# A change to a kernel

A Trainium2 kernel in raw Bass. Each change is traced through the code before it is run; then its result is given, and at the end why.

## The inputs

The reference program's inputs, by name, type and shape:

~~~text
L0_attn_a_x: float32 [2, 2048, 128]
L0_attn_a_Wq: float32 [128, 128]
L0_attn_a_bq: float32 [128]
L0_attn_a_Wk: float32 [128, 128]
L0_attn_a_bk: float32 [128]
L0_attn_a_Wv: float32 [128, 128]
L0_attn_a_bv: float32 [128]
L0_attn_a_Wo: float32 [128, 128]
L0_attn_a_bo: float32 [128]
L0_attn_b_W_up: float32 [128, 128]
L0_attn_b_W_v: float32 [128, 128]
L0_attn_b_W_proj: float32 [128, 128]
L0_attn_b_identity: float32 [128]
L0_attn_b_W_scan_raw: float32 [128, 128]
L0_ffn_Wg: float32 [128, 16]
L0_ffn_w1: float32 [16, 128, 512]
L0_ffn_w2: float32 [16, 512, 128]
~~~

## The kernel

This version passes the check below. Parts that the changes do not touch are left out, as marked.

~~~python
import concourse.bass as bass
from concourse import mybir
from contextlib import ExitStack
fp32 = mybir.dt.float32
bf16 = mybir.dt.bfloat16
i32 = mybir.dt.int32
ALU = mybir.AluOpType
ACT = mybir.ActivationFunctionType
AX = mybir.AxisListType
P = 128
B, T, D = 2, 2048, 128
N = B * T
H = 16
HD = D // H
# ... lines 15 to 17 left out
LEAST = -3e38
NEWTON = (15 / 8, -10 / 8, 3 / 8)
class Steps:
    def __init__(self, engine, semaphore, base=0):
        self.engine, self.semaphore, self.base, self.n = engine, semaphore, base, 0
    def then(self, instruction):
        self.n += 1
        instruction.then_inc(self.semaphore, 1)
        self.engine.wait_ge(self.semaphore, self.base + self.n)
# ... lines 27 to 44 left out
def project(nc, c, x, Wq, bq, Wk, bk, Wv, bv, Wo, bo, Wscan, q_parts, k_parts):
# ... lines 46 to 49 left out
    with ExitStack() as cx:
        def sb(name, shape, dt=fp32):
            return cx.enter_context(nc.sbuf_tensor(name, shape, dt))
        def ps(name, shape=(P, CH)):
            return cx.enter_context(nc.psum_tensor(name, list(shape), fp32))
        sem = stage_semaphores(nc, cx, "project_")
# ... lines 56 to 68 left out
        squares = sb("squares", [P, D])
# ... lines 70 to 73 left out
        psV = [ps(f"psV{u}") for u in range(2)]
        x_loaded = [sem(f"x_loaded{b}") for b in range(B)]
        w_loaded, b_loaded, made = sem("w_loaded"), sem("b_loaded"), sem("made")
# ... lines 77 to 79 left out
        xT_in_psum, xT_copied, v_in_psum, v_done, full_done = (
            sem(n) for n in ("xT_in_psum", "xT_copied", "v_in_psum", "v_done", "full_done"))
# ... lines 82 to 88 left out
        def _(sp):
# ... lines 90 to 97 left out
            sp.dma_start(bv_rows[:], bv.rearrange("(a d) -> a d", a=1).broadcast_to([P, D])).then_inc(b_loaded, 16)
            sp.dma_start(c.bo_rows[:], bo.rearrange("(a d) -> a d", a=1).broadcast_to([P, D])).then_inc(b_loaded, 16)
# ... lines 100 to 109 left out
        def _(pool):
            for t, value in ((c.ident, 0.0), (c.ident_b, 0.0), (c.mask_b, 0.0), (c.mask, 0.0), (c.select, 0.0),
                             (ones, 1.0)):
                nc.gpsimd.memset(t[:], value).then_inc(made, 1)
            pool.wait_ge(made, 6)
            for m in (c.ident, c.ident_b):
                nc.gpsimd.affine_select(out=m[:], in_=m[:], compare_op=ALU.not_equal, fill=1.0, base=0,
                                        pattern=[[-1, P]], channel_multiplier=1).then_inc(made, 1)
            nc.gpsimd.affine_select(out=c.mask_b[:], in_=c.mask_b[:], compare_op=ALU.is_ge, fill=MASKED, base=0,
                                    pattern=[[-1, P]], channel_multiplier=1).then_inc(made, 1)
            nc.gpsimd.affine_select(out=c.mask[:, 3 * P:], in_=c.mask[:, 3 * P:], compare_op=ALU.is_ge,
                                    fill=MASKED, base=0, pattern=[[-1, P]], channel_multiplier=1).then_inc(made, 1)
            for g in range(4):
                pool.wait_ge(made, 10 + g)
                nc.gpsimd.affine_select(out=c.select[:], in_=c.select[:], compare_op=ALU.not_equal, fill=1.0,
                                        base=-32 * g, pattern=[[-1, HD + 1]], channel_multiplier=1).then_inc(made, 1)
            def normalise(ch, u):
# ... lines 127 to 132 left out
                nc.gpsimd.tensor_tensor(xn[u][:], centred[u][:], rstd[sl].unsqueeze(2).broadcast_to([P, TC, D]),
                                        ALU.mult).then_inc(xn_ready, 1)
# ... lines 135 to 145 left out
        def _(dve):
# ... lines 147 to 164 left out
            with dve.Fori(0, NCH // 4) as it:
                for k in range(4):
# ... lines 167 to 178 left out
                    dve.wait_ge(v_in_psum, ch + 3)
                    nc.vector.tensor_tensor(c.V[:, :, bass.ds(ch, 1), :, :].rearrange("p h c i d -> p (c i) h d"),
                                            psV[u][:].rearrange("p (i h d) -> p i h d", i=TC, h=H),
                                            bv_rows[:].rearrange("p (h d) -> p h d", h=H).unsqueeze(1)
                                            .broadcast_to([P, TC, H, HD]), ALU.add).then_inc(v_done, 1)
# ... lines 184 to 186 left out
            nc.vector.tensor_scalar(c.S[:, 0, :], c.S_nat[:], norm[:, 2:3], None, ALU.mult).then_inc(norm_dve, 1)
            dve.wait_ge(norm_pe, 2)
            nc.vector.tensor_copy(c.S[:, 1, :], psT[0][:, 0:D]).then_inc(norm_dve, 1)
            dve.wait_ge(norm_dve, 3)
        @block.scalar
        def _(act):
# ... lines 193 to 196 left out
            nc.scalar.activation(squares[:], c.S_nat[:], ACT.Square, accum_out=norm[:, 0:1]).then_inc(norm_act, 1)
# ... lines 198 to 204 left out
            with act.Fori(0, NCH // 4) as it:
                for k in range(4):
                    ch, u = it * 4 + k, k % 2
                    act.wait_ge(xT_in_psum, ch + 3)
                    act.wait_ge(v_in_psum, ch + 1)
# ... lines 210 to 219 left out
        def _(pe):
            pe.sem_inc(xT_in_psum, 2)
            pe.sem_inc(v_in_psum, 2)
# ... lines 223 to 225 left out
            pe.wait_ge(made, 8)
# ... lines 227 to 234 left out
            with pe.Fori(0, NCH // 4) as it:
                for k in range(4):
# ... lines 237 to 251 left out
                    last.then_inc(v_in_psum, 1)
            pe.wait_ge(norm_dve, 2)
            pe.wait_ge(xT_copied, NCH + 2)
            nc.tensor.transpose(psT[0][:, 0:D], c.S[:, 0, :], c.ident[:]).then_inc(norm_pe, 1)
def constants(nc, cx, c):
    def sb(name, shape, dt=fp32):
        return cx.enter_context(nc.sbuf_tensor(name, shape, dt))
    c.ident = sb("ident", [P, P])
    c.ident_b = sb("ident_b", [P, P], bf16)
    c.X = sb("X", [P, NT, D])
    c.S = sb("S_pair", [P, 2, D])
def attention_tensors(nc, cx, c):
    def sb(name, shape, dt=fp32):
        return cx.enter_context(nc.sbuf_tensor(name, shape, dt))
# ... lines 266 to 273 left out
def attend(nc, c, q_parts, k_parts, max_dram):
    NH = B * H
    NQ = T // P
    G = 4
# ... lines 278 to 280 left out
    ROWS = P
    MROW = P - 2
    STEPS = [(g, kt) for g in range(G) for kt in range(4 * g + 4)]
    NS = len(STEPS)
# ... lines 285 to 293 left out
    with ExitStack() as cx:
        def sb(name, shape, dt=fp32):
            return cx.enter_context(nc.sbuf_tensor(name, shape, dt))
        def ps(name, shape=(P, 512), dt=fp32):
            return cx.enter_context(nc.psum_tensor(name, list(shape), dt))
        sem = stage_semaphores(nc, cx, "attend_")
# ... lines 300 to 327 left out
        ones_loaded, made, zeroed, v_staged = sem("ones_loaded"), sem("made"), sem("zeroed"), sem("v_staged")
# ... lines 329 to 347 left out
        def wait(engine, semaphore, value):
            if not isinstance(value, int) or value > 0:
                engine.wait_ge(semaphore, value)
# ... lines 351 to 358 left out
        def _(sp):
            def load(s, j, r):
                rows, cols = bass.ds(s % H * HD, HD), bass.ds(s // H * T, T)
# ... lines 362 to 387 left out
            sp.wait_ge(made, FILLED)
# ... lines 389 to 400 left out
        def _(pool):
            n = 0
            for t, value in [(t, 0.0) for t in Vp] + [(t, LEAST) for t in chunk_max] + [(probs0, 0.0), (ones_row, 1.0)]:
                nc.gpsimd.memset(t[:], value).then_inc(made, 1)
                n += 1
            pool.wait_ge(made, n)
            for t in Vp:
                nc.gpsimd.memset(t[:, :, HD:HD + 1], 1.0).then_inc(made, 1)
            nc.gpsimd.memset(b_tile[:], NEWTON[1])
            nc.gpsimd.tensor_scalar(a_ident[:], c.ident[:], NEWTON[0], None, ALU.mult).then_inc(made, 1)
            pool.wait_ge(made, n + R + 1)
            assert (n, n + R + 1) == (FILLED, MADE)
            nc.gpsimd.tensor_tensor(c.X[:], c.X[:], c.bo_rows[:].unsqueeze(1).broadcast_to([P, NT, D]), ALU.add)
            def section(s, j, r, exp, nxt):
                if nxt:
                    h, b = (s + 1) % H, (s + 1) // H
                    wait(pool, pv_done, (s - 1) * NBATCH + 1)
                    nc.gpsimd.tensor_copy(Vp[(r + 1) % R][:, :, 0:HD], c.V[:, bass.ds(h, 1), bass.ds(b * 4, 4), :, :]
                                          .rearrange("p h c i d -> p (h c i) d")).then_inc(v_staged, 1)
                if exp:
                    pool.wait_ge(misc_read, reads(s, "A") + 1)
                    nc.gpsimd.tensor_tensor(A_b[:], A[:], b_tile[:], ALU.mult).then_inc(newton_pool, 1)
                    pool.wait_ge(newton_pool, s * 2 + 1)
                    nc.gpsimd.tensor_tensor(Z[:], A_b[:], a_ident[:], ALU.add).then_inc(newton_pool, 1)
            sections(pool, section)
        @block.vector
        def _(dve):
# ... lines 428 to 430 left out
            dve.wait_ge(made, MADE)
            def negate_maxima(s, r, f):
                half = neg_max_b[r][:, f]
                nc.vector.tensor_reduce(neg_max[r][:, f, :], chunk_max[r][:, f * NQ // 2:(f + 1) * NQ // 2, :],
                                        axis=AX.X, op=ALU.max, negate=True).then_inc(neg_max_steps, 1)
# ... lines 436 to 440 left out
            def normalise(s):
                dve.wait_ge(combined, s * G)
# ... lines 443 to 447 left out
            def newton(s):
                dve.wait_ge(newton_mm, s * 3 + 2)
                dve.wait_ge(newton_pool, s * 2 + 2)
                nc.vector.scalar_tensor_tensor(out=Y[:], in0=newton_ps[:, 0:D], scalar=NEWTON[2], in1=Z[:],
                                               op0=ALU.mult, op1=ALU.add).then_inc(misc_read, 1)
            def section(s, j, r, exp, nxt):
                first = isinstance(s, int) and s <= 0
                r1 = (r + 1) % R
                for k, (i, ck) in enumerate(MAXES if nxt else []):
                    dve.wait_ge(max_scored, (s + 1) * NS + (k + 1))
                    scores, out = ps_max[(k + r1) % R], chunk_max[r1][:, i, ck:ck + 1]
                    if ck < i // 4:
                        nc.vector.tensor_reduce(out, scores[:], axis=AX.X, op=ALU.max).then_inc(max_reduced, 1)
                    else:
                        w = (i % 4 + 1) * P
                        dve.sem_inc(diagonals, 1)
                        nc.vector.tensor_tensor_reduce(out=scores[:, 0:w], in0=scores[:, 0:w], in1=c.mask[:, 4 * P - w:],
                                                       scale=1.0, scalar=LEAST, op0=ALU.add, op1=ALU.max,
# ... lines 466 to 483 left out
        def _(act):
            act.wait_ge(made, FILLED)
            def copy_rows(s, j, r, f):
                act.wait_ge(rows_in_psum, s * 2 + (f + 1))
                wait(act, max_rows_stored[f], s * 16)
                nc.scalar.activation(max_rows[f][:], rows_ps, ACT.Copy).then_inc(misc_read, 1)
            def copy_group(s, g):
                batches = s * NBATCH + (GROUP_END[g] + 1)
                act.wait_ge(pv_done, batches)
                wait(act, combined, s * G + (g - 1))
                nc.scalar.activation(O_sb[g % 2][:], ps_o[:], ACT.Copy).then_inc(o_copied, 1)
            def section(s, j, r, exp, nxt):
# ... lines 496 to 499 left out
                for n in range(NBATCH):
                    wait(act, pv_done, s * NBATCH + (1 - NBATCH if n == 0 else n - 3 if n <= 3 else n - 2))
                    for q in range(4):
# ... lines 503 to 507 left out
                        nc.scalar.activation(dst, ps_s[(k + r) % R][:, q0:], ACT.Exp, scale=SCALE).then_inc(exp_done, 1)
# ... lines 509 to 527 left out
        def _(pe):
            pe.wait_ge(made, MADE)
            def score(s, j, r, k):
# ... lines 531 to 538 left out
                wait(pe, exp_done, s * NS + (k - 2))
# ... lines 540 to 546 left out
            def score_for_max(s, j, r, k):
# ... lines 548 to 551 left out
                wait(pe, max_reduced, s * NS + (k - 2))
                nc.tensor.matmul(ps_max[(k + r) % R][:, 0:w], Q[r][0:MROW, i * P:(i + 1) * P],
                                 K[r][0:MROW, ck * QW:ck * QW + w], start=True, stop=True).then_inc(max_scored, 1)
            def products(s, r, n):
# ... lines 556 to 559 left out
                if STEPS[4 * n][1] == 0:
                    wait(pe, o_copied, s * G + g)
# ... lines 562 to 568 left out
            def combine(s, g):
                pe.wait_ge(o_copied, s * G + (g + 1))
# ... lines 571 to 578 left out
            def between(s, j, r, n, exp, nxt):
                first = isinstance(s, int) and s == 0
                j1, r1 = following(j, r)
                def misc(name):
                    wait(pe, misc_read, reads(s, name, nxt))
# ... lines 584 to 611 left out
                if n == 6:
                    nc.tensor.matmul(newton_ps[:, 0:D], c.S[:, 1, :], Y[:], start=True, stop=True)
                    nc.tensor.matmul(newton_ps[:, D:], Y[:], c.S[:, 1, :], start=True, stop=True).then_inc(newton_mm, 1)
# ... lines 615 to 630 left out
def project_out(nc, c):
    TC = 4
    NCH = NT // TC
    with ExitStack() as cx:
        sem = stage_semaphores(nc, cx, "project_out_")
# ... lines 636 to 670 left out
        def _(dve):
            for ch in range(NCH):
                dve.wait_ge(y_in_psum, ch + 1)
                x = c.X[:, ch * TC:(ch + 1) * TC, :].rearrange("p i d -> p (i d)")
                nc.vector.tensor_tensor(x, psY[ch % 2][:], x, ALU.add).then_inc(y_done, 1)
            dve.wait_ge(y_done, NCH)
E_ = 16
F = 512
CAP = (N + E_ - 1) // E_
ROW = D + 2
def moe(nc, c, name, Wg, w1, w2, dispatched, routed):
    J = NT
# ... lines 683 to 688 left out
    with ExitStack() as cx:
        def sb(n, shape, dt=fp32):
            return cx.enter_context(nc.sbuf_tensor(f"{name}_{n}", shape, dt))
        def ps(n, shape):
            return cx.enter_context(nc.psum_tensor(f"{name}_{n}", shape, fp32))
        sem = stage_semaphores(nc, cx, f"{name}_")
        X = c.X
# ... lines 696 to 701 left out
        rows = sb("rows", [P, J, ROW])
        best = sb("best", [P, J])
        work = sb("work", [P, J, E_])
        expd = sb("expd", [P, J, E_])
# ... lines 706 to 710 left out
        earlier = [sb(f"earlier{h}", [P, E_, (h + 1) * JH]) for h in range(2)]
# ... lines 712 to 730 left out
        wg_loaded, made, blanked, blank_made = (sem(n) for n in ("wg_loaded", "made", "blanked", "blank_made"))
# ... lines 732 to 760 left out
        def _(pool):
            nc.gpsimd.memset(blank[:], 0.0).then_inc(blank_made, 1)
            for t in restart:
                nc.gpsimd.memset(t[:], 1.0).then_inc(made, 1)
            nc.gpsimd.memset(up_to[:], 1.0).then_inc(made, 1)
            nc.gpsimd.memset(ones[:], 1.0).then_inc(made, 1)
            nc.gpsimd.memset(onehot[:, 0, :], 0.0).then_inc(made, 1)
            nc.gpsimd.iota(weight[:], pattern=[[0, J], [-1, E_]], base=E_, channel_multiplier=0,
                           allow_small_or_imprecise_dtypes=True).then_inc(made, 1)
            nc.gpsimd.iota(token[:], pattern=[[P, J]], base=0, channel_multiplier=1,
                           allow_small_or_imprecise_dtypes=True).then_inc(made, 1)
            pool.wait_ge(blank_made, 1)
            pool.wait_ge(made, 7)
            nc.gpsimd.iota(blank[:, :, D:D + 1], pattern=[[1, J]], base=N, channel_multiplier=J,
                           allow_small_or_imprecise_dtypes=True).then_inc(blank_made, 1)
            for t in restart:
                nc.gpsimd.memset(t[:, :, 0:1], 0.0).then_inc(made, 1)
            nc.gpsimd.affine_select(out=up_to[:], in_=up_to[:], compare_op=ALU.is_ge, fill=0.0, base=0,
                                    pattern=[[1, P]], channel_multiplier=-1).then_inc(made, 1)
            pool.wait_ge(blanked, 32)
            for half in range(2):
                pool.wait_ge(rows_copied, (half + 1) * NCH // 2)
                pool.wait_ge(slots_ready, 3 * (half + 1))
                for j in range(half * JH, (half + 1) * JH):
                    pool.indirect_dma_start(dispatched, bass.IndirectOffsetOnAxis(ap=slot_i[:, j:j + 1], axis=0),
                                            rows[:, j, :], None).then_inc(scattered, 16)
# ... lines 787 to 795 left out
        def _(dve):
            steps = Steps(dve, steps_done)
            for j in range(J):
                nc.vector.bn_stats(st[:, j:j + 1, :], X[:, j:j + 1, :]).then_inc(stats, 1)
# ... lines 800 to 803 left out
            def normalise(half):
                for ch in range(half * NCH // 2, (half + 1) * NCH // 2):
# ... lines 806 to 808 left out
                    for i in range(TC):
                        j = ch * TC + i
                        nc.vector.tensor_scalar(xs[ch % 4][:, i, :], X[:, j, :], mean[:, j:j + 1], rstd[:, j:j + 1],
                                                ALU.subtract, ALU.mult).then_inc(xs_ready, 1)
            def route(half):
# ... lines 814 to 819 left out
                nc.vector.tensor_tensor(expd[:, tiles], logits[half], best_b, ALU.subtract).then_inc(slots_ready, 1)
# ... lines 821 to 833 left out
                loc1, valid, first_slot, slot, trash, diff, dest, total = (small[:, k, tiles] for k in range(8))
                steps.then(nc.vector.tensor_reduce(loc1, place[:, tiles], axis=AX.X, op=ALU.add))
                nc.vector.tensor_scalar(valid, loc1, float(CAP), None, ALU.is_le)
                nc.vector.tensor_scalar(trash, token[:, tiles], float(N), None, ALU.add)
                steps.then(nc.vector.tensor_scalar(first_slot, rank[:, tiles], -float(CAP), float(E_ * CAP - 1), ALU.mult,
                                                   ALU.add))
                steps.then(nc.vector.tensor_tensor(slot, first_slot, loc1, ALU.add))
                steps.then(nc.vector.tensor_tensor(diff, slot, trash, ALU.subtract))
                steps.then(nc.vector.tensor_tensor(slot, diff, valid, ALU.mult))
                steps.then(nc.vector.tensor_tensor(dest, slot, trash, ALU.add))
                nc.vector.tensor_copy(slot_i[:, tiles], dest).then_inc(slots_ready, 1)
                nc.vector.tensor_copy(rows[:, tiles, D], token[:, tiles])
                dve.wait_ge(exp_done, half + 1)
                steps.then(nc.vector.tensor_reduce(total, work[:, tiles], axis=AX.X, op=ALU.add))
                nc.vector.reciprocal(rows[:, tiles, D + 1], total).then_inc(slots_ready, 1)
                assert steps.n == 5 + (half + 1) * HALF_STEPS
            dve.wait_ge(made, 10)
# ... lines 851 to 854 left out
            for e in range(E_):
# ... lines 856 to 864 left out
                for s in range(S2):
                    nc.vector.tensor_scalar(y[u][:, s, :], psY[u][:, s * D:(s + 1) * D],
                                            d_sb[:, e * S2 + s, D + 1:D + 2], None, ALU.mult).then_inc(y_done, 1)
        @block.scalar
        def _(act):
            act.wait_ge(steps_done, 4)
            nc.scalar.activation(std[:], var[:], ACT.Sqrt).then_inc(std_done, 1)
            def copy_tokens(ch):
# ... lines 873 to 876 left out
                nc.scalar.activation(rows[:, ch * TC:(ch + 1) * TC, 0:D], xs[ch % 4][:], ACT.Copy)\
                  .then_inc(rows_copied, 1)
            def copy_totals(half):
                tiles = slice(half * JH, (half + 1) * JH)
# ... lines 881 to 886 left out
                nc.scalar.activation(work[:, tiles], expd[:, tiles], ACT.Exp).then_inc(exp_done, 1)
# ... lines 888 to 909 left out
        def _(pe):
# ... lines 911 to 925 left out
            def count(half):
                mine = slice(half * JH * E_, (half + 1) * JH * E_)
# ... lines 928 to 932 left out
            pe.wait_ge(made, 10)
# ... lines 934 to 979 left out
LANES = 4
W_LANE = D // LANES
SC = 4
CW = N // SC // P
SHIFTS = [1 << k for k in range(T.bit_length() - 1)]
PAD = SHIFTS[-1]
RMS_EPS = 1e-8
def scan_tensors(nc, cx, c):
    def sb(name, shape, dt=fp32):
        return cx.enter_context(nc.sbuf_tensor(name, shape, dt))
    c.X2 = c.X[:].rearrange("p (c j) d -> p c j d", c=SC)
    c.q = sb("q", [P, SC, CW, D])
    c.v2 = sb("v2", [P, SC, CW, D])
    c.Wproj_T = sb("Wproj_T", [P, D])
    c.L = [sb(f"L{ch}", [P, CW, D]) for ch in range(SC)]
    c.U = [sb(f"U{u}", [P, CW, D]) for u in range(2)]
    c.UT = [sb(f"UT{u}", [P, CW * P]) for u in range(2)]
def token_rows(t, ch):
    return t.rearrange("(c j p) d -> p c j d", c=SC, j=CW)[:, bass.ds(ch, 1), :, :].rearrange("p c j d -> p (c j) d")
def padded_rows(t, ch, shift=0):
    first = ch // (SC // B) * (PAD + T) + PAD + ch % (SC // B) * (CW * P) - shift
    return t[first:first + CW * P, :].rearrange("(j p) d -> p j d", j=CW)
def scan_inputs(nc, c, routed, W_up, W_v, W_proj, identity, scanned):
    with ExitStack() as cx:
        def sb(name, shape, dt=fp32):
            return cx.enter_context(nc.sbuf_tensor(name, shape, dt))
        def ps(name):
            return cx.enter_context(nc.psum_tensor(name, [P, CW * P], fp32))
        sem = stage_semaphores(nc, cx, "scan_inputs_")
# ... lines 1009 to 1015 left out
        psQ, psV = ps("psQ_b"), ps("psV_b")
# ... lines 1017 to 1022 left out
        xn_ready, xT_in_psum, xT_copied, q_in_psum, v_in_psum, q_copied, v_copied = (
            sem(n) for n in ("xn_ready", "xT_in_psum", "xT_copied", "q_in_psum", "v_in_psum", "q_copied", "v_copied"))
        block = cx.enter_context(nc.Block())
        @block.sync
        def _(sp):
            for ch in range(SC):
                sp.dma_start(c.L[ch][:], token_rows(routed, ch)).then_inc(loaded[ch], 16)
            for m, w in enumerate((W_up, W_v, W_proj)):
                sp.dma_start(W_nat[:, m, :], w).then_inc(w_loaded, 16)
            sp.dma_start(ident_row[:], identity.rearrange("(a d) -> a d", a=1).broadcast_to([P, D]))\
              .then_inc(identity_loaded, 16)
            sp.wait_ge(identity_loaded, 16)
            for t in scanned:
                for b in range(B):
                    pads = t[b * (PAD + T):b * (PAD + T) + PAD, :].rearrange("(p j) d -> p j d", j=PAD // P)
                    sp.dma_start(pads, ident_row[:].unsqueeze(1).broadcast_to([P, PAD // P, D])).then_inc(padded, 16)
# ... lines 1039 to 1044 left out
        def _(pool):
            for ch in range(SC):
                pool.wait_ge(loaded[ch], 16)
                nc.gpsimd.tensor_tensor(c.X2[:, ch], c.X2[:, ch], c.L[ch][:], ALU.add).then_inc(summed, 1)
        @block.vector
        def _(dve):
# ... lines 1051 to 1053 left out
            tiles = c.X
            for ch in range(SC):
                dve.wait_ge(summed, ch + 1)
                for j in range(CW):
                    i = ch * CW + j
# ... lines 1059 to 1064 left out
            def normalise(ch):
                if ch >= 2:
                    dve.wait_ge(xT_in_psum, ch - 1)
                for j in range(CW):
                    i = ch * CW + j
                    last = nc.vector.tensor_scalar(c.U[ch % 2][:, j, :], c.X2[:, ch, j, :], mean[:, i:i + 1],
                                                   rstd[:, i:i + 1], ALU.subtract, ALU.mult)
# ... lines 1072 to 1074 left out
            for ch in range(SC):
                if ch + 2 < SC:
                    normalise(ch + 2)
                dve.wait_ge(v_in_psum, ch + 1)
                nc.vector.tensor_copy(c.v2[:, ch].rearrange("p j d -> p (j d)"), psV[:]).then_inc(v_copied, 1)
            dve.wait_ge(v_copied, SC)
        @block.scalar
        def _(act):
            act.wait_ge(stat_steps, 4)
            nc.scalar.activation(std[:], var[:], ACT.Sqrt).then_inc(std_done, 1)
            def copy_tokens(ch):
                act.wait_ge(xT_in_psum, ch + 1)
                if ch >= 2:
                    act.wait_ge(v_in_psum, ch - 1)
                nc.scalar.activation(c.UT[ch % 2][:], psT[ch % 2][:], ACT.Copy).then_inc(xT_copied, 1)
# ... lines 1090 to 1096 left out
        def _(pe):
# ... lines 1098 to 1102 left out
            def turn(ch):
# ... lines 1104 to 1106 left out
                for j in range(CW):
                    last = nc.tensor.transpose(psT[ch % 2][:, j * P:(j + 1) * P], c.U[ch % 2][:, j, :], c.ident[:])
                last.then_inc(xT_in_psum, 1)
            turn(0)
            for ch in range(SC):
                if ch + 1 < SC:
                    turn(ch + 1)
                pe.wait_ge(xT_copied, ch + 1)
                for m, (dst, read, ready) in enumerate(((psQ, q_copied, q_in_psum), (psV, v_copied, v_in_psum))):
                    if ch >= 1:
                        pe.wait_ge(read, ch)
                    for j in range(CW):
                        last = nc.tensor.matmul(dst[:, j * D:(j + 1) * D], c.UT[ch % 2][:, j * P:(j + 1) * P],
                                                W_T[:, m, :], start=True, stop=True)
                    last.then_inc(ready, 1)
def scan(nc, c, scanned):
    LA, LW, CE = LANES, W_LANE, CW * D
    NS = len(SHIFTS)
    G = NS * SC
    ROWS = CW * LA
    HC = CW // 2
    LAG = 3
    with ExitStack() as cx:
        def sb(name, shape, dt=fp32):
            return cx.enter_context(nc.sbuf_tensor(name, shape, dt))
        def ps(name, width):
            return cx.enter_context(nc.psum_tensor(name, [P, width], fp32))
# ... lines 1134 to 1165 stand in the diff
                section(ch, 0, ch, True)
            with engine.Fori(1, NS) as s:
                for ch in range(SC):
                    section(s * SC + ch, s, ch, True)
            for k in range(LAG):
                section(G + k, NS, k, False)
        def wait(engine, semaphore, value):
            if not isinstance(value, int) or value > 0:
                engine.wait_ge(semaphore, value)
        def reached(g, lag):
            return not isinstance(g, int) or 0 <= g - lag < G
        @block.sync
        def _(sp):
            for ch in range(SC):
                sp.dma_start(c.L[ch][:], padded_rows(scanned[0], ch, SHIFTS[0])).then_inc(l_loaded[ch], 16)
            for s in range(NS - 1):
                for ch in range(SC):
                    sp.wait_ge(x_new, s * SC + ch + 1)
                    sp.dma_start(padded_rows(scanned[(s + 1) % 2], ch), c.q[:, ch]).then_inc(x_stored[ch], 16)
# ... lines 1185 to 1229 stand in the diff
                    dve.wait_ge(best_done, g)
                    nc.vector.tensor_tensor(shifted[:], scores, best[:].unsqueeze(2).broadcast_to([P, LA * CW, LA]),
                                            ALU.subtract).then_inc(shifted_done, 1)
                    dve.wait_ge(exp_done, g)
# ... lines 1234 to 1260 stand in the diff
            def section(g, s, ch, head):
                u, v = ch % 2, 1 - ch % 2
                def copy_z(half):
                    cols = slice(half * CE // 2, (half + 1) * CE // 2)
                    act.wait_ge(zT_in_psum, (g - 2) * 2 + (half + 1))
                    nc.scalar.activation(zT[:, cols], psZT[:, cols], ACT.Copy).then_inc(zT_copied, 1)
                def copy_u(half):
                    cols = slice(half * CE // 2, (half + 1) * CE // 2)
                    act.wait_ge(u_in_psum, g * 2 + (half + 1))
                    nc.scalar.activation(c.UT[u][:, cols], psU[:], ACT.Copy).then_inc(uT_copied, 1)
                if reached(g, 1):
# ... lines 1272 to 1298 stand in the diff
            chunks(act, section)
        @block.tensor
        def _(pe):
# ... lines 1302 to 1309 stand in the diff
                                                is_transpose=True)
                    last.then_inc(sT_in_psum, 1)
                def turn_scores():
                    pe.wait_ge(sT_copied, g)
                    wait(pe, shifted_done, g - 1)
                    nc.tensor.transpose(psS[:, P:2 * P], scores_T[:], c.ident[:]).then_inc(s_in_psum, 1)
                def sum_z(tiles):
                    for j in tiles:
                        for m in range(LA):
                            last = nc.tensor.matmul(psZT[:, j * P:(j + 1) * P], weighted[u][:, j * LA + m, :, :].rearrange("p l d -> p (l d)"), c.ident[:],
                                                    start=m == 0, stop=m == LA - 1, is_transpose=True)
                    if tiles[-1] in (HC - 1, CW - 1):
                        last.then_inc(zT_in_psum, 1)
                def turn_z(half):
                    pe.wait_ge(zT_copied, (g - 2) * 2 + (half + 1))
                    for j in range(half * HC, (half + 1) * HC):
                        last = nc.tensor.transpose(psZ[:, j * D:(j + 1) * D], zT[:, j * P:(j + 1) * P], c.ident[:])
                    last.then_inc(z_in_psum, 1)
                def sum_u(half):
                    wait(pe, uT_copied, g * 2 + half)
                    for j in range(half * HC, (half + 1) * HC):
                        for k, t in enumerate((c.L[ch][:, j, :], c.q[:, ch, j, :])):
                            last = nc.tensor.matmul(psU[:, j % HC * P:(j % HC + 1) * P], t, c.ident[:], start=k == 0,
                                                    stop=k == 1, is_transpose=True)
                    last.then_inc(u_in_psum, 1)
# ... lines 1335 to 1341 stand in the diff
                    turn_scores()
                if reached(g, 2):
                    sum_z(range(HC // 2, HC))
                if head:
                    pe.wait_ge(l_loaded[ch], s * 16 + 16)
# ... lines 1347 to 1364 stand in the diff
        def ps(name):
            return cx.enter_context(nc.psum_tensor(name, [P, CW * P], fp32))
        sem = stage_semaphores(nc, cx, "scan_outputs_")
        psT = [ps(f"psT_o{u}") for u in range(2)]
        psY = [ps(f"psY_o{u}") for u in range(2)]
        gated, gT_in_psum, gT_copied, y_in_psum, y_done = (
            sem(n) for n in ("gated", "gT_in_psum", "gT_copied", "y_in_psum", "y_done"))
        block = cx.enter_context(nc.Block())
        @block.gpsimd
        def _(pool):
            for ch in range(SC):
                if ch >= 2:
                    pool.wait_ge(gT_in_psum, ch - 1)
                nc.gpsimd.tensor_tensor(c.U[ch % 2][:], c.q[:, ch], c.v2[:, ch], ALU.mult).then_inc(gated, 1)
        @block.tensor
        def _(pe):
            for ch in range(SC):
                pe.wait_ge(gated, ch + 1)
                if ch >= 2:
                    pe.wait_ge(gT_copied, ch - 1)
                for j in range(CW):
                    last = nc.tensor.transpose(psT[ch % 2][:, j * P:(j + 1) * P], c.U[ch % 2][:, j, :], c.ident[:])
                last.then_inc(gT_in_psum, 1)
# ... lines 1388 to 1390 left out
                for j in range(CW):
                    last = nc.tensor.matmul(psY[ch % 2][:, j * D:(j + 1) * D], c.UT[ch % 2][:, j * P:(j + 1) * P],
# ... lines 1393 to 1395 left out
        def _(act):
            for ch in range(SC):
# ... lines 1398 to 1400 left out
                nc.scalar.activation(c.UT[ch % 2][:], psT[ch % 2][:], ACT.Copy).then_inc(gT_copied, 1)
        @block.vector
        def _(dve):
            for ch in range(SC):
                dve.wait_ge(y_in_psum, ch + 1)
                nc.vector.tensor_tensor(c.X2[:, ch].rearrange("p j d -> p (j d)"), psY[ch % 2][:],
                                        c.X2[:, ch].rearrange("p j d -> p (j d)"), ALU.add).then_inc(y_done, 1)
            dve.wait_ge(y_done, SC)
def final_sum(nc, c, routed, out):
    with ExitStack() as cx:
        r_sb = [cx.enter_context(nc.sbuf_tensor(f"r_last{ch}", [P, CW, D], fp32)) for ch in range(SC)]
        sem = stage_semaphores(nc, cx, "final_sum_")
# ... lines 1413 to 1424 left out
        def _(dve):
            for ch in range(SC):
                dve.wait_ge(loaded[ch], 16)
                nc.vector.tensor_tensor(r_sb[ch][:], c.X[:, ch * CW:(ch + 1) * CW, :], r_sb[ch][:], ALU.add)\
# ... lines 1429 to 1474 left out
~~~

## The check

Each version is built for the chip and then run in the instruction-level simulator with its race detector on. The run must end, and the outputs must be finite and agree with the reference within bounds. A version can fail by a data race, a semaphore race, a deadlock, NaN or inf, wrong values, a read of memory that it has not written, or a refusal by the build. The simulator fills memory that was never written with NaN and refuses most reads of bytes that still belong to an earlier tile.

## Change 1, to the kernel above

~~~diff
--- before.py
+++ after.py
@@ -1134,32 +1134,27 @@
         sem = stage_semaphores(nc, cx, "scan_")
         lane_products = [sb(f"lane_products{u}", [P, LA, ROWS, LW]) for u in range(2)]
         weighted = [sb(f"weighted{u}", [P, ROWS, LA, LW]) for u in range(2)]
-        z_normed = sb("z_normed", [P, CW, D])
-        squares = sb("z_squares", [P, ROWS, LW])
+        squares = [sb(f"z_squares{u}", [P, CW, LA, LW + 1]) for u in range(2)]
         zT = sb("zT", [P, CE])
         scores_T = sb("scores_T", [P, P])
         best = sb("best_score", [P, LA * CW])
         shifted = sb("shifted_scores", [P, LA * CW, LA])
         expd = sb("exp_scores", [P, LA, ROWS])
         total = sb("total", [P, LA, CW])
-        total_sq = [sb(f"total_sq{u}", [P, LA, CW]) for u in range(2)]
-        ss, with_eps, lane_ms, log_ms, rs = (sb(n, [P, CW, LA]) for n in ("ss", "with_eps", "lane_ms", "log_ms", "rs"))
-        lane_sq = sb("lane_sq", [P, CW, LA])
+        mean_sq, log_ms, rs = (sb(n, [P, CW, LA]) for n in ("mean_sq", "log_ms", "rs"))
         psV, psZT, psZ = (ps(n, CE) for n in ("psV_s", "psZT", "psZ"))
         psU, psS = ps("psU", CE // 2), ps("psS", CE // 2)
         scores = psS[:, P:2 * P].rearrange("p (r m) -> p r m", m=LA)
         l_loaded = [sem(f"l_loaded{ch}") for ch in range(SC)]
         x_stored = [sem(f"x_stored{ch}") for ch in range(SC)]
-        made = sem("made_s")
-        p_pool, p_dve, x_new = (sem(n) for n in ("p_pool", "p_dve", "x_new"))
+        p_done, x_new = sem("p_done"), sem("x_new")
         sT_in_psum, sT_copied, s_in_psum = (sem(n) for n in ("sT_in_psum", "sT_copied", "s_in_psum"))
         best_done, shifted_done, exp_done, total_done, weighed = (
             sem(n) for n in ("best_done", "shifted_done", "exp_done", "total_done", "weighed"))
         u_in_psum, uT_copied, v_in_psum = (sem(n) for n in ("u_in_psum", "uT_copied", "v_in_psum"))
         zT_in_psum, zT_copied, z_in_psum, z_done = (
             sem(n) for n in ("zT_in_psum", "zT_copied", "z_in_psum", "z_done"))
-        squared, total_sq_done, ss_done, eps_done, ms_done, rs_log, rs_done = (
-            sem(n) for n in ("squared", "total_sq_done", "ss_done", "eps_done", "ms_done", "rs_log", "rs_done"))
+        squared, ms_done, rs_log, rs_done = (sem(n) for n in ("squared", "ms_done", "rs_log", "rs_done"))
         block = cx.enter_context(nc.Block())
         def chunks(engine, section):
             for ch in range(SC):
@@ -1185,45 +1180,35 @@
                     sp.wait_ge(x_stored[ch], 16 * (s + 1))
                     sp.dma_start(c.L[ch][:], padded_rows(scanned[(s + 1) % 2], ch, SHIFTS[s + 1]))\
                       .then_inc(l_loaded[ch], 16)
-        def lane_product(engine, ch, l, out):
-            return engine.tensor_tensor(
+        def lane_product(ch, l, out):
+            return nc.gpsimd.tensor_tensor(
                 out[:, l].rearrange("p (j m) d -> p j m d", m=LA),
                 c.L[ch][:, :, l * LW:(l + 1) * LW].unsqueeze(2).broadcast_to([P, CW, LA, LW]),
                 c.q[:, ch].rearrange("p j (m d) -> p j m d", m=LA), ALU.mult)
         @block.gpsimd
         def _(pool):
-            for l in range(LA):
-                nc.gpsimd.memset(lane_sq[:, :, l], (l + 1) ** 2 / LW).then_inc(made, 1)
             def section(g, s, ch, head):
-                if reached(g, 3):
-                    pool.wait_ge(z_done, g - 2)
-                    nc.gpsimd.tensor_tensor(c.q[:, (ch - 3) % SC], c.L[(ch - 3) % SC][:], z_normed[:], ALU.add)\
-                      .then_inc(x_new, 1)
                 if head:
-                    out = lane_products[ch % 2]
                     pool.wait_ge(l_loaded[ch], s * 16 + 16)
                     wait(pool, sT_in_psum, g - 1)
-                    lane_product(nc.gpsimd, ch, 1, out)
-                    lane_product(nc.gpsimd, ch, 2, out)
-                    lane_product(nc.gpsimd, ch, 3, out).then_inc(p_pool, 1)
+                    for l in range(LA):
+                        last = lane_product(ch, l, lane_products[ch % 2])
+                    last.then_inc(p_done, 1)
             chunks(pool, section)
-            pool.wait_ge(x_new, G)
         @block.vector
         def _(dve):
-            dve.wait_ge(made, LA)
             def section(g, s, ch, head):
                 u, v = ch % 2, 1 - ch % 2
                 if reached(g, 3):
                     dve.wait_ge(rs_done, g - 2)
-                    wait(dve, x_new, g - 3)
-                    nc.vector.tensor_tensor(z_normed[:].rearrange("p j (l d) -> p (j l) d", l=LA),
+                    nc.vector.tensor_tensor(psZ[:].rearrange("p (r d) -> p r d", d=LW),
                                             psZ[:].rearrange("p (r d) -> p r d", d=LW),
                                             rs[:].rearrange("p j l -> p (j l)").unsqueeze(2)
                                             .broadcast_to([P, ROWS, LW]), ALU.mult).then_inc(z_done, 1)
-                if head:
-                    dve.wait_ge(l_loaded[ch], s * 16 + 16)
-                    wait(dve, sT_in_psum, g - 1)
-                    lane_product(nc.vector, ch, 0, lane_products[u]).then_inc(p_dve, 1)
+                    dve.wait_ge(z_done, g - 2)
+                    nc.vector.tensor_tensor(c.q[:, (ch - 3) % SC].rearrange("p j d -> p (j d)"), psZ[:],
+                                            c.L[(ch - 3) % SC][:].rearrange("p j d -> p (j d)"), ALU.add)\
+                      .then_inc(x_new, 1)
                 if reached(g, 1):
                     dve.wait_ge(s_in_psum, g)
                     nc.vector.tensor_reduce(best[:], scores, axis=AX.X, op=ALU.max).then_inc(best_done, 1)
@@ -1234,27 +1219,24 @@
                     nc.vector.tensor_reduce(total[:].rearrange("p l j -> p (l j)"),
                                             expd[:].rearrange("p l (j m) -> p (l j) m", m=LA), axis=AX.X, op=ALU.add)\
                       .then_inc(total_done, 1)
-                    dve.wait_ge(v_in_psum, g)
                     wait(dve, zT_in_psum, (g - 2) * 2)
-                    nc.vector.tensor_tensor(weighted[v][:],
-                                            expd[:].rearrange("p l r -> p r l").unsqueeze(3).broadcast_to([P, ROWS, LA, LW]),
-                                            psV[:].rearrange("p (r d) -> p r d", d=LW).unsqueeze(2)
-                                            .broadcast_to([P, ROWS, LA, LW]), ALU.mult).then_inc(weighed, 1)
-                    dve.wait_ge(total_done, g)
-                    nc.vector.scalar_tensor_tensor(out=total_sq[v][:], in0=total[:], scalar=LW * RMS_EPS, in1=total[:],
-                                                   op0=ALU.mult, op1=ALU.mult).then_inc(total_sq_done, 1)
+                    for half in range(2):
+                        rows = slice(half * ROWS // 2, (half + 1) * ROWS // 2)
+                        dve.wait_ge(v_in_psum, (g - 1) * 2 + (half + 1))
+                        nc.vector.tensor_tensor(weighted[v][:, rows],
+                                                expd[:, :, rows].rearrange("p l r -> p r l").unsqueeze(3)
+                                                .broadcast_to([P, ROWS // 2, LA, LW]),
+                                                psV[:, half * CE // 2:(half + 1) * CE // 2]
+                                                .rearrange("p (r d) -> p r d", d=LW).unsqueeze(2)
+                                                .broadcast_to([P, ROWS // 2, LA, LW]), ALU.mult).then_inc(weighed, 1)
                 if reached(g, 2):
                     dve.wait_ge(squared, g - 1)
-                    nc.vector.tensor_reduce(ss[:].rearrange("p j l -> p (j l)"), squares[:], axis=AX.X, op=ALU.add)\
-                      .then_inc(ss_done, 1)
-                    dve.wait_ge(ss_done, g - 1)
-                    dve.wait_ge(total_sq_done, g - 1)
-                    nc.vector.tensor_tensor(with_eps[:], ss[:], total_sq[u][:].rearrange("p l j -> p j l"), ALU.add)\
-                      .then_inc(eps_done, 1)
-                    dve.wait_ge(eps_done, g - 1)
                     wait(dve, rs_log, g - 2)
-                    nc.vector.tensor_tensor(lane_ms[:], with_eps[:], lane_sq[:], ALU.mult).then_inc(ms_done, 1)
+                    nc.vector.tensor_reduce(mean_sq[:].rearrange("p j l -> p (j l)"),
+                                            squares[u][:].rearrange("p j l d -> p (j l) d"), axis=AX.X, op=ALU.add)\
+                      .then_inc(ms_done, 1)
             chunks(dve, section)
+            dve.wait_ge(x_new, G)
         @block.scalar
         def _(act):
             act.preload_act_table_set("natural_log_exp_and_others")
@@ -1272,27 +1254,32 @@
                     act.wait_ge(sT_in_psum, g)
                     nc.scalar.activation(scores_T[:], psS[:, 0:P], ACT.Copy).then_inc(sT_copied, 1)
                     act.wait_ge(shifted_done, g)
-                    wait(act, weighed, g - 1)
+                    wait(act, weighed, g * 2 - 2)
                     nc.scalar.activation(expd[:].rearrange("p l r -> p (l r)"), shifted[:].rearrange("p r m -> p (r m)"),
                                          ACT.Exp, scale=LW ** -0.5).then_inc(exp_done, 1)
                 if reached(g, 2):
                     copy_z(0)
                 if head:
                     copy_u(0)
+                if reached(g, 1):
+                    act.wait_ge(total_done, g)
+                    wait(act, ms_done, g - 2)
+                    for l in range(LA):
+                        nc.scalar.activation(squares[v][:, :, l, LW], total[:, l, :], ACT.Square,
+                                             scale=(l + 1) * RMS_EPS ** 0.5)
                 if reached(g, 2):
                     copy_z(1)
-                    wait(act, ss_done, g - 2)
-                    for half in range(2):
-                        act.wait_ge(z_in_psum, (g - 2) * 2 + (half + 1))
-                        last = nc.scalar.activation(squares[:, half * ROWS // 2:(half + 1) * ROWS // 2]
-                                                    .rearrange("p r d -> p (r d)"),
-                                                    psZ[:, half * CE // 2:(half + 1) * CE // 2], ACT.Square)
+                    act.wait_ge(z_in_psum, (g - 2) * 2 + 2)
+                    for l in range(LA):
+                        last = nc.scalar.activation(squares[u][:, :, l, 0:LW],
+                                                    psZ[:].rearrange("p (j l d) -> p j l d", l=LA, d=LW)[:, :, l, :],
+                                                    ACT.Square, scale=(l + 1) * LW ** -0.5)
                     last.then_inc(squared, 1)
                 if head:
                     copy_u(1)
                 if reached(g, 2):
                     act.wait_ge(ms_done, g - 1)
-                    nc.scalar.activation(log_ms[:], lane_ms[:], ACT.Ln).then_inc(rs_log, 1)
+                    nc.scalar.activation(log_ms[:], mean_sq[:], ACT.Ln).then_inc(rs_log, 1)
                     act.wait_ge(rs_log, g - 1)
                     wait(act, z_done, g - 2)
                     nc.scalar.activation(rs[:], log_ms[:], ACT.Exp, scale=-0.5).then_inc(rs_done, 1)
@@ -1302,8 +1289,7 @@
             def section(g, s, ch, head):
                 u, v = ch % 2, 1 - ch % 2
                 def sum_scores():
-                    pe.wait_ge(p_dve, g)
-                    pe.wait_ge(p_pool, g)
+                    pe.wait_ge(p_done, g)
                     products = lane_products[v][:].rearrange("p l r d -> p (l r) d")
                     for d in range(LW):
                         last = nc.tensor.matmul(psS[:, 0:P], products[:, :, d], c.ident[:], start=d == 0, stop=d == LW - 1,
@@ -1335,7 +1321,7 @@
                 if reached(g, 1):
                     sum_scores()
                 if reached(g, 2):
-                    pe.wait_ge(weighed, g - 1)
+                    pe.wait_ge(weighed, g * 2 - 2)
                     wait(pe, zT_copied, (g - 2) * 2)
                     sum_z(range(0, HC // 2))
                 if reached(g, 1):
@@ -1347,18 +1333,18 @@
                     sum_u(0)
                 if reached(g, 2):
                     sum_z(range(HC, CW))
-                    wait(pe, z_done, g - 2)
+                    wait(pe, x_new, g - 2)
                     turn_z(0)
                     turn_z(1)
                 if head:
                     sum_u(1)
-                    wait(pe, weighed, g)
-                    for j in range(CW):
-                        if j % HC == 0:
-                            pe.wait_ge(uT_copied, g * 2 + j // HC + 1)
-                        last = nc.tensor.matmul(psV[:, j * D:(j + 1) * D], c.UT[u][:, j * P:(j + 1) * P], c.S[:, 0, :],
-                                                start=True, stop=True)
-                    last.then_inc(v_in_psum, 1)
+                    for half in range(2):
+                        wait(pe, weighed, g * 2 + (half - 1))
+                        pe.wait_ge(uT_copied, g * 2 + (half + 1))
+                        for j in range(half * HC, (half + 1) * HC):
+                            last = nc.tensor.matmul(psV[:, j * D:(j + 1) * D], c.UT[u][:, j * P:(j + 1) * P],
+                                                    c.S[:, 0, :], start=True, stop=True)
+                        last.then_inc(v_in_psum, 1)
             chunks(pe, section)
 def scan_outputs(nc, c):
     with ExitStack() as cx:
~~~

### Trace

1. The diff, hunk by hunk.
- Tensors: `z_normed`, `total_sq`, `ss`, `with_eps`, `lane_ms`, `lane_sq` go. `squares` becomes two tensors [P, 8, 4, 33]; `mean_sq` is new.
- Semaphores: `made`, `p_pool`, `p_dve`, `total_sq_done`, `ss_done`, `eps_done` go; `p_done` is new.
- Pool: computes all four lane products and no longer writes `c.q`.
- DVE: scales `psZ` in place, writes `c.q` and increments `x_new`. `weighted` is written in two halves. One reduction gives `mean_sq`.
- ACT: the epsilon term is squared into column `LW` of `squares[v]`; four scaled squares replace two; the `weighed` wait becomes `g*2-2`.
- PE: waits on `p_done`, on `weighed` at doubled counts, and on `x_new` before `turn_z`; `psV` is written in halves with two `v_in_psum` increments.

2. Constants: CW = 4096/4/128 = 8, CE = 1024, ROWS = 32, LW = 32, LA = 4, SC = 4. PSUM per partition: `psV`, `psZT`, `psZ` take 2 banks each and `psU`, `psS` 1 each, 8 in all, unchanged. SBUF per partition: `squares` goes from 4096 to 8448 bytes, `z_normed` frees 4096, and the small tensors free 256 + 256 + 128. The net is 640 − 256 = 384 bytes less. Space closes. None of the removed names remains in the printed code of `scan`.

3. Are the new numbers the same? Old: (ss + 32·eps·total²)·(l+1)²/32. New: 32 terms `((l+1) * LW ** -0.5 * z)²` plus `((l+1) * RMS_EPS ** 0.5 * total)²`, which is (l+1)²·z²/32 + (l+1)²·eps·total². The sums are equal. `psZ` is split as (j l d), `squares` is indexed [j, l, d], and `mean_sq` [j, l] flattens as (j l), matching `rs`. `total[:, l, :]` is [P, 8] and `squares[v][:, :, l, LW]` is [P, 8]. The values close.

4. Does Pool read `c.q[:, ch]` before DVE has updated it? Section g reads what element g-4 wrote, which is `x_new` count g-3. Pool waits `l_loaded[ch]` >= s*16+16. SP issued that load after `x_new` >= (s-1)*4+ch+1 = g-3 and after the full `x_stored[ch]` count. For g = 4: SP waits `x_new` 1, stores, loads, and `l_loaded[0]` reaches 32. This chain orders Pool's read after DVE's write. For s = 0 the initial `c.q` comes from an earlier stage, as before.

5. `lane_products[ch % 2]`: Pool waits `sT_in_psum` g-1, which is element g-2, the last reader of that parity. Only the fourth product increments `p_done`. The Trainium skill's GPSIMD reference says each core starts the next instruction after its own share and an instruction completes when all eight cores are done, so the last completion covers the first three. The four write disjoint `l` slices and none reads another's output. PE waits `p_done` g for element g-1, which matches.

6. DVE now overwrites `c.q[(ch-3) % SC]` in section g, element g-3. Could Pool or PE still be reading it? `rs_done` g-2 follows `ms_done`, `squared`, and `turn_z` of element g-3 on PE, whose queue has already passed `sum_u` and `sum_scores` of that element, the latter behind `p_done`. The same chain includes Pool's `l_loaded` wait, so DVE's read of `c.L` also follows its load. The next load of that `c.L` waits for `x_new`. Closed.

7. In-place `psZ`: output fp32, in0 from PSUM, in1 `rs` from SBUF, so one PSUM input. The next instruction waits `z_done` g-2, exactly this element's count (g = 3: count 1), and then reads `psZ` with `c.L` from SBUF. Output and input patterns coincide element for element, and a PSUM operand keeps the two-port modes off. Could ACT still be reading `psZ`? Its squares precede `rs_done` on ACT's strict FIFO, and the log waits on `ms_done` behind `squared`. Could PE overwrite it early? `turn_z` for element g-2 waits `x_new` g-2, which is element g-3. For g = 2 the value is 0 and is skipped; for g = 3 it is 1. No bank is shared at one time.

8. `psV` and `weighted`, by counts. PE at element g half h waits `weighed` g*2+h-1, the read of the same half of element g-1. At g = 0 the values are -1 and 0, skipped; at g = 1 they are 1 and 2; at g = 4 they are 7 and 8. DVE in section g waits `v_in_psum` (g-1)*2+h+1: 1 and 2 at g = 1. Each half is 512 fp32, one bank, so PE on one half and DVE on the other meet no collision. `weighted[v]` is reused after `zT_in_psum` (g-2)*2, element g-3. `sum_z` waits `weighed` 2g-2, both halves of element g-2. `uT_copied` g*2+h+1 agrees with the copied half.

9. `expd`: ACT waits `weighed` g*2-2, both halves of element g-2, before writing element g-1. The total reduction precedes those in DVE order and ACT also awaited its `total_done` in the previous section. Closed.

10. `total` is now read by ACT without an increment. Does DVE overwrite it too soon? DVE writes `total` for the next element only after `exp_done` g+1, whose activation is queued on ACT behind the four epsilon squares of section g. The Trainium skill's PSUM page gives ScalarE a strict FIFO queue, so that completion covers the reads.

11. `squares` parity: section g writes the epsilon column to `squares[v]` for element g-1; section g+1 reads it as `squares[u]`, the same tensor. The earlier reader is element g-3 with `ms_done` g-2, which is the new wait. The data columns for element g-2 need `ms_done` g-3, already passed. All 33 columns are written by ACT before `squared`: epsilon columns one section earlier, data columns just before. At g = 1, v = 0; at g = 2, u = 0. No unwritten byte is reduced. `mean_sq` is rewritten after `rs_log` g-2, and `rs` after `z_done` g-2.

12. Is there a cycle? ACT section g: exp, `copy_z(0)`, `copy_u(0)`, then `total_done` g, which DVE reaches after `exp_done` g alone. `ms_done` g-2 comes from DVE section g-1. PE reaches `sum_z(range(HC, CW))` after `sum_u(0)`, then waits `x_new` g-2 from the start of DVE section g, whose `rs_done` g-2 is from ACT section g-1. Then `turn_z` feeds the squares, DVE's `squared` g-1 follows, and ACT's `copy_u(1)` needs only PE's `sum_u(1)`. PE's final waits need DVE's `weighed` for `v_in_psum` of section g-1. No wait points forward.

13. Tail: sections G, G+1, G+2 run `reached(g, 1)` once, `reached(g, 2)` twice and `reached(g, 3)` three times. `x_new` ends at G, where `dve.wait_ge(x_new, G)` stands. Each semaphore is incremented by one engine in order, or by one DMA at a time per chunk.

14. Operand limits: `weighted[v][:, rows]` has three free dims of 16, 4, 32, no more than before. One DVE write now spans both `psZ` banks; the Trainium skill limits a matmul output to one bank and states no such limit for VectorE writes. That is the only residual doubt for the build.

15. Weighing: no fault was found. The riskiest new access is the in-place scaling of `psZ` followed by the write of `c.q` from DVE. It is closed by `dve.wait_ge(z_done, g - 2)`, PE's `wait(pe, x_new, g - 2)` and Pool's `l_loaded` wait behind SP's `x_new`. The forecast is a pass.

Verdict before the run: it passes the check (chance of passing: 90 in 100).

### Result

The version passed the check. It also gave the right result on a Trainium2 chip.

## Why change 1 passed

A near version failed with a data race:

~~~text
PsumBankConflict: PSUM bank conflict (core 0): PE WRITE(psS) and the earlier DVE WRITE(psS) both use PSUM bank 7, partitions 0-31, and nothing orders them: the earlier instruction is DVE instruction #2455 and engine PE is only synchronized with DVE instructions through #2451.
Prior Instruction I-6931 : DVE Memset out=[dt.float32@psS_set+387:[[512, 128], [4, 8]]] mode=Const constant=1056964608  update:S[scan_made_s]++1
[cut]
~~~

From that version to this one (the hunks that bear on the fault; 5 others are left out):

~~~diff
--- before.py
+++ after.py
@@ -1142,13 +1142,10 @@
         expd = sb("exp_scores", [P, LA, ROWS])
         total = sb("total", [P, LA, CW])
-        ss, with_eps, lane_ms, log_ms, rs = (sb(n, [P, CW, LA]) for n in ("ss", "with_eps", "lane_ms", "log_ms", "rs"))
+        mean_sq, log_ms, rs = (sb(n, [P, CW, LA]) for n in ("mean_sq", "log_ms", "rs"))
         psV, psZT, psZ = (ps(n, CE) for n in ("psV_s", "psZT", "psZ"))
         psU, psS = ps("psU", CE // 2), ps("psS", CE // 2)
         scores = psS[:, P:2 * P].rearrange("p (r m) -> p r m", m=LA)
-        total_sq = [psS[:, 2 * P + u * ROWS:2 * P + (u + 1) * ROWS].rearrange("p (l j) -> p l j", l=LA) for u in range(2)]
-        lane_sq = psS[:, 3 * P:3 * P + ROWS].rearrange("p (j l) -> p j l", l=LA)
         l_loaded = [sem(f"l_loaded{ch}") for ch in range(SC)]
         x_stored = [sem(f"x_stored{ch}") for ch in range(SC)]
-        made = sem("made_s")
         p_done, x_new = sem("p_done"), sem("x_new")
         sT_in_psum, sT_copied, s_in_psum = (sem(n) for n in ("sT_in_psum", "sT_copied", "s_in_psum"))
@@ -1202,7 +1198,4 @@
         @block.vector
         def _(dve):
-            for l in range(LA):
-                nc.vector.memset(lane_sq[:, :, l], (l + 1) ** 2 / LW).then_inc(made, 1)
-            dve.wait_ge(made, LA)
             def section(g, s, ch, head):
                 u, v = ch % 2, 1 - ch % 2
~~~

The delicate bank is `psS`. PE writes scores into it and DVE reads `scores` from it, and by the Trainium skill's PSUM page disjoint columns of one bank and quadrant still collide, so every PE write must be ordered with every DVE access.

In the near version `lane_sq` lay in `psS` at `3 * P`. The reported Memset is at +387, which is 3·128 + 3, so `l` = 3. Its constant 1056964608 is 0.5 = 16/32. It increments `made`, which in the printed lines only DVE waits on. PE's first write to `psS`, likely in `sum_scores`, waits for `p_done` from Pool, which no DVE memset precedes. The message says the same: DVE #2455, PE synchronised only through #2451.

This version has no such memset, and both the factor (l+1)²/LW and the epsilon term ride in `Square` scales that write SBUF `squares`. DVE's remaining accesses to `psS` are reads. The last, for `shifted`, precedes `weighed` on DVE. PE's `wait(pe, weighed, g * 2 + (half - 1))` reaches 2g at half 1 of section g, before `sum_scores` of section g+1. `sT_copied` orders ACT's read before `turn_scores`. The rule that decides the case is the PSUM page's bank × quadrant rule, confirmed by the message.

The trace in hindsight. Steps 7, 8, 11 and 12 carry the forecast: `x_new` before `turn_z`, split `weighed` counts (7 and 8 at g = 4), `squares` parity, and no forward wait; recounted, all hold. Step 2's 384 bytes is also right. The gap is `psS`: it appears only in the bank total of step 2, and no step orders PE's `sum_scores` after DVE's read of `scores` in the same bank. The near version fell in that bank too, but on DVE's start-up memset, not on this read. The pass settles step 14's doubt about one DVE write over both `psZ` banks, for the build and for this run on the chip.

To carry over. When small constants or scratch move into or out of a PSUM bank that the tensor engine also writes, check that engine's first write against every other engine's access to the bank, start-up memsets included. Disjoint columns give no protection, and a semaphore that only the writing engine waits on orders nothing for PE unless a later increment of that engine reaches PE through waits.
